# A change to a kernel

A Trainium2 kernel in raw Bass. Each change is traced through the code before it is run; then its result is given, and at the end why.

## The inputs

From the reference program:

~~~python
kernel_name = 'mk_xattn_ffn_d1_seqx_r4_4c352e'
~~~

The reference program's inputs, by name, type and shape:

~~~text
x: float32 [4, 512, 512]
ctx_1024: float32 [4, 512, 256]
L0_xattn_Wq: float32 [128, 256]
L0_xattn_bq: float32 [128]
L0_xattn_Wk: float32 [128, 256]
L0_xattn_bk: float32 [128]
L0_ffn_W_up: float32 [512, 512]
L0_ffn_W_down: float32 [512, 512]
L0_ffn_W_gate: float32 [8, 512]
L0_ffn_W_expert: float32 [512, 512]
~~~

## The kernel

This version passes the check below. Lines that stand in the diff are not repeated here, as marked.

~~~python
from contextlib import ExitStack
import concourse.bass as bass
from concourse import mybir
ALU = mybir.AluOpType
ACT = mybir.ActivationFunctionType
AX = mybir.AxisListType
F32 = mybir.dt.float32
# ... lines 8 to 14 stand in the diff
    KT = D // P
    L = LT * P
# ... lines 17 to 22 stand in the diff
        return es.enter_context(nc.sbuf_tensor(name, shape, dt))
    def bank(name):
        return es.enter_context(nc.psum_tensor(name, [P, 512], F32))
    def sem(name):
        return es.enter_context(nc.semaphore(name))
    with es:
        x_sb = sb("x_sb", [P, LT, D])
        xT_sb = sb("xT_sb", [P, KT, L])
        xT_hi = sb("xT_hi", [P, KT, L], PART)
        xT_lo = sb("xT_lo", [P, KT, L], PART)
        ctx_sb = sb("ctx_sb", [P, CT, L])
        ctx_hi = sb("ctx_hi", [P, CT, L], PART)
        ctx_lo = sb("ctx_lo", [P, CT, L], PART)
        qk_hi = sb("qk_hi", [P, 2, L], PART)
        qk_lo = sb("qk_lo", [P, 2, L], PART)
        attn = sb("attn", [P, KT, D])
        attnT_hi = sb("attnT_hi", [P, KT, D], PART)
        attnT_lo = sb("attnT_lo", [P, KT, D], PART)
        x2 = sb("x2", [P, LT, D])
        y = sb("y", [P, LT, D])
        yT_hi = sb("yT_hi", [P, KT, L], PART)
        yT_lo = sb("yT_lo", [P, KT, L], PART)
        hT_hi = sb("hT_hi", [P, KT, L], PART)
        hT_lo = sb("hT_lo", [P, KT, L], PART)
        base = sb("base", [P, LT, D])
        out_sb = sb("out_sb", [P, LT, D])
        wqk = sb("wqk", [P, CT, 2, H])
        wqk_hi = sb("wqk_hi", [P, CT, 2, H], PART)
        wqk_lo = sb("wqk_lo", [P, CT, 2, H], PART)
        bias = sb("bias", [P, 2])
        bias_scaled = sb("bias_scaled", [P, 2])
        wgate = sb("wgate", [P, KT, E])
        wgate_hl = sb("wgate_hl", [P, KT, 2, E], PART)
        wexp = sb("wexp", [P, KT, D])
        wexp_hi = sb("wexp_hi", [P, KT, D], PART)
        wexp_lo = sb("wexp_lo", [P, KT, D], PART)
        wup = sb("wup", [P, KT, D])
        wup_hi = sb("wup_hi", [P, KT, D], PART)
        wup_lo = sb("wup_lo", [P, KT, D], PART)
        wdown = sb("wdown", [P, KT, D])
        wdown_hi = sb("wdown_hi", [P, KT, D], PART)
        wdown_lo = sb("wdown_lo", [P, KT, D], PART)
        identity = sb("identity", [P, P])
        minus_half = sb("minus_half", [P, LT])
# ... lines 67 to 74 stand in the diff
        rstd1 = sb("rstd1", [P, LT])
        stats2 = sb("stats2", [P, LT, 6])
        mean_var2 = sb("mean_var2", [P, LT, 2])
        mean2 = sb("mean2", [P, LT])
        var2 = sb("var2", [P, LT])
        rstd2 = sb("rstd2", [P, LT])
        logits = sb("logits", [P, LT, E])
        top = sb("top", [P, LT, 8])
        top_one = sb("top_one", [P, LT])
        neg_top = sb("neg_top", [P, LT])
        top_exp = sb("top_exp", [P, LT, 2])
        top_sum = sb("top_sum", [P, LT])
        top_inv = sb("top_inv", [P, LT])
        top_prob = sb("top_prob", [P, LT, 2])
        route = sb("route", [P, LT])
        small = [bank("small0"), bank("small1")]
        turned = [bank("turned0"), bank("turned1")]
        big = [bank(f"big{i}") for i in range(4)]
        ctx_in, x_in, xT_in = sem("ctx_in"), sem("x_in"), sem("xT_in")
        wqk_in, wexp_in, wup_in, wdown_in = sem("wqk_in"), sem("wexp_in"), sem("wup_in"), sem("wdown_in")
        out_stored = [sem(f"out_stored{t}") for t in range(LT)]
        identity_ready = sem("identity_ready")
        wqk_hi_ready, wqk_split = sem("wqk_hi_ready"), sem("wqk_split")
        wexp_hi_ready, wexp_split = sem("wexp_hi_ready"), sem("wexp_split")
        wup_hi_ready, wup_split = sem("wup_hi_ready"), sem("wup_split")
        wdown_hi_ready, wdown_split = sem("wdown_hi_ready"), sem("wdown_split")
        ctx_hi_ready, ctx_split = sem("ctx_hi_ready"), sem("ctx_split")
        xT_hi_ready, xT_split = sem("xT_hi_ready"), sem("xT_split")
        proj_ready = sem("proj_ready")
        qk_hi_ready, qk_split = sem("qk_hi_ready"), sem("qk_split")
# ... lines 105 to 111 stand in the diff
            sem("stats1_ready"), sem("mean1_ready"), sem("var1_ready"), sem("rstd1_ready"))
        mix_ready = sem("mix_ready")
        x2_ready, stats2_ready, mean2_ready = sem("x2_ready"), sem("stats2_ready"), sem("mean2_ready")
        var2_ready, rstd2_ready, y_ready = sem("var2_ready"), sem("rstd2_ready"), sem("y_ready")
        gate_ready, logits_ready, top_ready, neg_top_ready = (
            sem("gate_ready"), sem("logits_ready"), sem("top_ready"), sem("neg_top_ready"))
        top_exp_ready, top_inv_ready, top_prob_ready, route_ready = (
            sem("top_exp_ready"), sem("top_inv_ready"), sem("top_prob_ready"), sem("route_ready"))
# ... lines 120 to 125 stand in the diff
            with eng.Fori(1, B - 1) as b:
                body(b, False, False)
            body(B - 1, False, True)
# ... lines 129 to 136 stand in the diff
            sp.dma_start(wgate[:], WgateT).then_inc(wexp_in, 16)
            sp.dma_start(wup[:], WupT).then_inc(wup_in, 16)
# ... lines 139 to 145 stand in the diff
                    sp.wait_ge(x2_ready, b * LT + LT)
                    sp.dma_start(x_sb[:], x[b + 1]).then_inc(x_in, 16)
                for t in range(LT):
                    sp.wait_ge(out_ready, b * LT + t + 1)
                    sp.dma_start(out[b, :, t, :], out_sb[:, t, :]).then_inc(out_stored[t], 16)
            over_batches(sp, body)
            for t in range(LT):
                sp.wait_ge(out_stored[t], B * 16)
        @block.tensor
        def _(pe):
            def product(bank_out, lhs_hi, lhs_lo, rhs_hi, rhs_lo, n):
                for k in range(n):
                    pe.matmul(bank_out, lhs_hi(k), rhs_hi(k), start=(k == 0), stop=False)
                    pe.matmul(bank_out, lhs_hi(k), rhs_lo(k), start=False, stop=False)
# ... lines 160 to 166 stand in the diff
            def energies(b, tiles):
# ... lines 168 to 177 stand in the diff
                    mm = pe.transpose(turned[n % 2][:, k * P:(k + 1) * P], src[:, k * P:(k + 1) * P], identity[:])
                mm.then_inc(turned_ready, 1)
            def turn_attn(b, tiles, first=False):
                for m in tiles:
                    if m >= 2 or not first:
                        pe.wait_ge(turned_split, b * (KT + LT) + m - 1)
                    pe.wait_ge(attn_ready, b * KT + m + 1)
                    turn(m, attn[:, m, :])
            def turn_y(b, t):
                pe.wait_ge(turned_split, b * (KT + LT) + KT + t - 1)
                pe.wait_ge(y_ready, b * LT + t + 1)
                turn(KT + t, y[:, t, :])
            def mix(b, t, first):
                if t == 0:
                    pe.wait_ge(turned_split, b * (KT + LT) + KT)
                    pe.wait_ge(xT_split, b + 1)
                if not first:
                    pe.wait_ge(out_ready, b * LT + t + 1 - LT)
# ... lines 196 to 222 stand in the diff
            def down(b, t, first):
                if first and t == 0:
                    pe.wait_ge(wdown_split, 1)
                if t == 0:
                    pe.wait_ge(hT_split, b * KT + KT)
                rows = slice(t * P, t * P + P)
                product(big[t][:], lambda k: hT_hi[:, k, rows], lambda k: hT_lo[:, k, rows],
                        lambda k: wdown_hi[:, k, :], lambda k: wdown_lo[:, k, :], KT).then_inc(down_ready, 1)
            pe.wait_ge(wqk_split, 1)
            project(0)
            energies(0, range(KT))
            pe.wait_ge(identity_ready, 2)
            turn_attn(0, range(KT), first=True)
            def body(b, first, last):
                mix(b, 0, first)
                mix(b, 1, first)
                mix(b, 2, first)
# ... lines 240 to 262 stand in the diff
                    turn_attn(b + 1, (0, 1))
                down(b, 2, first)
                if not last:
                    turn_attn(b + 1, (2, 3))
                down(b, 3, first)
            over_batches(pe, body)
        @block.scalar
        def _(act):
            def qk_high(b):
                for i in range(2):
                    act.wait_ge(proj_ready, b * 2 + i + 1)
                    nc.scalar.activation(qk_hi[:, i, :], small[1 - i][:], ACT.Identity,
                                         bias=bias_scaled[:, i:i + 1]).then_inc(qk_hi_ready, 1)
# ... lines 276 to 282 stand in the diff
                nc.scalar.copy(to[:, :, t * P:(t + 1) * P],
                               turned[n % 2][:].rearrange("p (k c) -> p k c", k=KT)).then_inc(turned_hi_ready, 1)
            def gate_exp(b, t):
                act.wait_ge(neg_top_ready, b * LT + t + 1)
                nc.scalar.activation(top_exp[:, t, :], top[:, t, 0:2], ACT.Exp, bias=neg_top[:, t:t + 1],
                                     scale=1 / W_SCALE, accum_out=top_sum[:, t:t + 1]).then_inc(top_exp_ready, 1)
# ... lines 289 to 319 stand in the diff
                relu_high(b, 1)
                relu_high(b, 2)
# ... lines 322 to 327 stand in the diff
                        turned_high(b + 1, m, attnT_hi, m)
# ... lines 329 to 338 stand in the diff
                    dve.wait_ge(proj_ready, b * 2)
                nc.vector.tensor_copy(ctx_hi[:], ctx_sb[:]).then_inc(ctx_hi_ready, 1)
            def xT_high(b):
                dve.wait_ge(xT_in, b * 16 + 16)
                nc.vector.tensor_copy(xT_hi[:], xT_sb[:]).then_inc(xT_hi_ready, 1)
            def qk_low(b):
                for i in range(2):
                    dve.wait_ge(qk_hi_ready, b * 2 + i + 1)
                    nc.vector.scalar_tensor_tensor(out=qk_lo[:, i, :], in0=small[1 - i][:], scalar=bias_scaled[:, i:i + 1],
                                                   in1=qk_hi[:, i, :], op0=ALU.add, op1=ALU.subtract).then_inc(qk_split, 1)
# ... lines 349 to 371 stand in the diff
                nc.vector.tensor_tensor(lo[:, :, cols], turned[n % 2][:].rearrange("p (k c) -> p k c", k=KT),
                                        hi[:, :, cols], ALU.subtract).then_inc(turned_split, 1)
            def variance1(b):
                dve.wait_ge(x_in, b * 16 + 16)
                nc.vector.bn_stats(stats1[:, 0, :], x_sb[:, 0, :]).then_inc(stats1_ready, 1)
                for t in range(1, LT):
                    dve.wait_ge(stats1_ready, b * LT + t)
                    nc.vector.bn_stats(stats1[:, t, :], x_sb[:, t, :]).then_inc(stats1_ready, 1)
                    nc.vector.bn_aggr(mean_var1[:, t - 1, :], stats1[:, t - 1, :]).then_inc(mean1_ready, 1)
                dve.wait_ge(stats1_ready, b * LT + LT)
                dve.wait_ge(mean1_ready, b * LT + LT - 1)
                nc.vector.tensor_scalar(var1[:, 0:LT - 1], mean_var1[:, 0:LT - 1, 1], EPS, A_SCALE**2,
                                        ALU.add, ALU.mult).then_inc(var1_ready, 1)
                nc.vector.bn_aggr(mean_var1[:, LT - 1, :], stats1[:, LT - 1, :]).then_inc(mean1_ready, 1)
                dve.wait_ge(mean1_ready, b * LT + LT)
                nc.vector.tensor_scalar(var1[:, LT - 1:LT], mean_var1[:, LT - 1, 1:2], EPS, A_SCALE**2,
                                        ALU.add, ALU.mult).then_inc(var1_ready, 1)
            def residual(b, t):
                dve.wait_ge(mix_ready, b * LT + t + 1)
                if t == 0:
                    dve.wait_ge(rstd1_ready, b + 1)
                nc.vector.scalar_tensor_tensor(out=x2[:, t, :], in0=big[t][:], scalar=rstd1[:, t:t + 1], in1=x_sb[:, t, :],
                                               op0=ALU.mult, op1=ALU.add).then_inc(x2_ready, 1)
                dve.wait_ge(x2_ready, b * LT + t + 1)
                nc.vector.bn_stats(stats2[:, t, :], x2[:, t, :]).then_inc(stats2_ready, 1)
                dve.wait_ge(stats2_ready, b * LT + t + 1)
                nc.vector.tensor_scalar(mean2[:, t:t + 1], stats2[:, t, 1:2], stats2[:, t, 4:5], 0.5,
                                        ALU.add, ALU.mult).then_inc(mean2_ready, 1)
                nc.vector.bn_aggr(mean_var2[:, t, :], stats2[:, t, :]).then_inc(mean2_ready, 1)
                dve.wait_ge(mean2_ready, (b * LT + t + 1) * 2)
                nc.vector.tensor_scalar(var2[:, t:t + 1], mean_var2[:, t, 1:2], EPS, None, ALU.add).then_inc(var2_ready, 1)
            def norm_y(b, t):
                dve.wait_ge(rstd2_ready, b * LT + t + 1)
                nc.vector.tensor_scalar(y[:, t, :], x2[:, t, :], mean2[:, t:t + 1], rstd2[:, t:t + 1],
# ... lines 406 to 412 stand in the diff
                nc.vector.max(top[:, t, :], logits[:, t, :]).then_inc(top_ready, 1)
# ... lines 414 to 420 stand in the diff
                nc.vector.tensor_scalar(top_prob[:, t, :], top_exp[:, t, :], top_inv[:, t:t + 1], 1 / W_SCALE,
                                        ALU.mult, ALU.mult).then_inc(top_prob_ready, 1)
                dve.wait_ge(top_prob_ready, b * LT + t + 1)
# ... lines 424 to 430 stand in the diff
                nc.vector.scalar_tensor_tensor(out=hT_lo[:, f, :], in0=big[f][:], scalar=0.0, in1=hT_hi[:, f, :],
# ... lines 432 to 455 stand in the diff
                residual(b, 2)
                norm_y(b, 1)
                turned_low(b, KT + 0, yT_hi, yT_lo, 0)
                residual(b, 3)
                norm_y(b, 2)
                turned_low(b, KT + 1, yT_hi, yT_lo, 1)
# ... lines 462 to 483 stand in the diff
                relu_low(b, 1)
                if not last:
                    xT_high(b + 1)
# ... lines 487 to 497 stand in the diff
                    turned_low(b + 1, 0, attnT_hi, attnT_lo, 0)
                    turned_low(b + 1, 1, attnT_hi, attnT_lo, 1)
                finish(b, 2)
                if not last:
                    turned_low(b + 1, 2, attnT_hi, attnT_lo, 2)
                    turned_low(b + 1, 3, attnT_hi, attnT_lo, 3)
                finish(b, 3)
            over_batches(dve, body)
        @block.gpsimd
        def _(pool):
            nc.gpsimd.memset(identity[:], 0.0).then_inc(identity_ready, 1)
            pool.wait_ge(identity_ready, 1)
            nc.gpsimd.affine_select(out=identity[:], in_=identity[:], compare_op=ALU.not_equal, fill=1.0, base=0,
# ... lines 511 to 519 stand in the diff
            def power1(b):
                pool.wait_ge(var1_ready, b * 2 + 2)
                nc.gpsimd.tensor_tensor(rstd1[:], var1[:], minus_half[:], ALU.pow).then_inc(rstd1_ready, 1)
# ... lines 523 to 536 stand in the diff
def kernel(**inputs):
    import numpy as np
    import concourse.bacc as bacc
    from concourse.bass_utils import run_bass_kernel_spmd
    def tiled(a, rows, cols):
        return np.ascontiguousarray(a.reshape(rows, P, cols).transpose(1, 0, 2))
    x = np.asarray(inputs["x"])
    ctx = np.asarray(inputs["ctx_1024"])
    B, L, D = x.shape
    C = ctx.shape[2]
    wq, wk = np.asarray(inputs["L0_xattn_Wq"]), np.asarray(inputs["L0_xattn_Wk"])
    wg = np.asarray(inputs["L0_ffn_W_gate"])
    arrays = {
        "x": np.stack([tiled(x[b], L // P, D) for b in range(B)]),
        "xT": np.stack([tiled(x[b].T, D // P, L) for b in range(B)]),
        "ctxT": np.stack([tiled(ctx[b].T, C // P, L) for b in range(B)]),
        "WqkT": np.ascontiguousarray(np.stack([tiled(wq.T, C // P, wq.shape[0]), tiled(wk.T, C // P, wk.shape[0])], axis=2)),
        "bqk": np.ascontiguousarray(np.stack([np.asarray(inputs["L0_xattn_bq"]), np.asarray(inputs["L0_xattn_bk"])], axis=1)),
        "WupT": tiled(np.asarray(inputs["L0_ffn_W_up"]).T, D // P, D),
        "WdownT": tiled(np.asarray(inputs["L0_ffn_W_down"]).T, D // P, D),
        "Wexpert": tiled(np.asarray(inputs["L0_ffn_W_expert"]), D // P, D),
        "WgateT": tiled(wg.T, D // P, wg.shape[0]),
    }
    nc = bacc.Bacc("TRN2", target_bir_lowering=False, num_devices=1)
    args = [nc.dram_tensor(f"in_{name}", a.shape, mybir.dt.from_np(a.dtype), kind="ExternalInput").ap()
            for name, a in arrays.items()]
    args.append(nc.dram_tensor("out", (B, P, L // P, D), F32, kind="ExternalOutput").ap())
    build(nc, *args)
    r = run_bass_kernel_spmd(nc, [{f"in_{name}": a for name, a in arrays.items()}], core_ids=[0])
    got = np.asarray(r.results[0]["out"]).reshape(B, P, L // P, D)
    return np.ascontiguousarray(got.transpose(0, 2, 1, 3)).reshape(B, L, D)
~~~

## The check

Each version is built for the chip and then run in the instruction-level simulator with its race detector on. The run must end, and the outputs must be finite and agree with the reference within bounds. A version can fail by a data race, a semaphore race, a deadlock, NaN or inf, wrong values, a read of memory that it has not written, or a refusal by the build. The simulator fills memory that was never written with NaN and refuses most reads of bytes that still belong to an earlier tile.

## Change 1, to the kernel above

~~~diff
--- before.py
+++ after.py
@@ -8,7 +8,6 @@
 PART = mybir.dt.float16
 P = 128
 W_SCALE = 2.0**4
-A_SCALE = 2.0**10
 EPS = 1e-5
 def build(nc, x, xT, ctxT, WqkT, bqk, WupT, WdownT, Wexpert, WgateT, out):
     B, _, LT, D = x.shape
@@ -17,6 +16,7 @@
     CT = ctxT.shape[2]
     H = WqkT.shape[3]
     E = WgateT.shape[2]
+    A_SCALE = float(D)
     assert D == L and H == P and E == 8
     es = ExitStack()
     def sb(name, shape, dt=F32):
@@ -67,8 +67,8 @@
         neg_max = sb("neg_max", [P, KT])
         row_max = sb("row_max", [P, KT])
         row_sum = sb("row_sum", [P, KT])
-        row_scale = sb("row_scale", [P, KT])
         row_mean = sb("row_mean", [P, KT])
+        row_inv = sb("row_inv", [P, KT])
         stats1 = sb("stats1", [P, LT, 6])
         mean_var1 = sb("mean_var1", [P, LT, 2])
         var1 = sb("var1", [P, LT])
@@ -105,7 +105,7 @@
         energy_ready = sem("energy_ready")
         max_ready, neg_max_ready = sem("max_ready"), sem("neg_max_ready")
         exp_ready = sem("exp_ready")
-        row_scale_ready, row_mean_ready = sem("row_scale_ready"), sem("row_mean_ready")
+        row_mean_ready, row_inv_ready = sem("row_mean_ready"), sem("row_inv_ready")
         attn_ready = sem("attn_ready")
         turned_ready, turned_hi_ready, turned_split = sem("turned_ready"), sem("turned_hi_ready"), sem("turned_split")
         stats1_ready, mean1_ready, var1_ready, rstd1_ready = (
@@ -120,6 +120,10 @@
         expert_ready, base_ready = sem("expert_ready"), sem("base_ready")
         up_ready, hT_hi_ready, hT_split = sem("up_ready"), sem("hT_hi_ready"), sem("hT_split")
         down_ready, out_ready = sem("down_ready"), sem("out_ready")
+        def energy_bank(b, m):
+            return big[m] if isinstance(b, int) and b == 0 else small[m % 2]
+        def expert_bank(t, last):
+            return small[0] if last and t == LT - 1 else big[t]
         block = es.enter_context(nc.Block())
         def over_batches(eng, body):
             body(0, True, False)
@@ -129,8 +133,6 @@
         @block.sync
         def _(sp):
             sp.dma_start(ctx_sb[:], ctxT[0]).then_inc(ctx_in, 16)
-            sp.dma_start(wqk[:], WqkT).then_inc(wqk_in, 16)
-            sp.dma_start(bias[:], bqk).then_inc(wqk_in, 16)
             sp.dma_start(xT_sb[:], xT[0]).then_inc(xT_in, 16)
             sp.dma_start(x_sb[:], x[0]).then_inc(x_in, 16)
             sp.dma_start(wexp[:], Wexpert).then_inc(wexp_in, 16)
@@ -139,7 +141,7 @@
             sp.dma_start(wdown[:], WdownT).then_inc(wdown_in, 16)
             def body(b, first, last):
                 if not last:
-                    sp.wait_ge(ctx_split, b + 1)
+                    sp.wait_ge(ctx_split, b * CT + CT)
                     sp.dma_start(ctx_sb[:], ctxT[b + 1]).then_inc(ctx_in, 16)
                     sp.wait_ge(xT_split, b + 1)
                     sp.dma_start(xT_sb[:], xT[b + 1]).then_inc(xT_in, 16)
@@ -160,7 +162,7 @@
                     mm = pe.matmul(bank_out, lhs_lo(k), rhs_hi(k), start=False, stop=(k == n - 1))
                 return mm
             def project(b):
-                pe.wait_ge(ctx_split, b + 1)
+                pe.wait_ge(ctx_split, b * CT + CT)
                 for i in range(2):
                     product(small[1 - i][:], lambda c: wqk_hi[:, c, i, :], lambda c: wqk_lo[:, c, i, :],
                             lambda c: ctx_hi[:, c, :], lambda c: ctx_lo[:, c, :], CT).then_inc(proj_ready, 1)
@@ -168,10 +170,10 @@
                 for m in tiles:
                     if m == 0:
                         pe.wait_ge(qk_split, b * 2 + 2)
-                    if m >= 2:
+                    if m >= 2 and energy_bank(b, m) is small[m % 2]:
                         pe.wait_ge(exp_ready, b * KT + m - 1)
                     rows = slice(m * P, m * P + P)
-                    product(small[m % 2][:], lambda k: qk_hi[:, 0, rows], lambda k: qk_lo[:, 0, rows],
+                    product(energy_bank(b, m)[:], lambda k: qk_hi[:, 0, rows], lambda k: qk_lo[:, 0, rows],
                             lambda k: qk_hi[:, 1, :], lambda k: qk_lo[:, 1, :], 1).then_inc(energy_ready, 1)
             def turn(n, src):
                 for k in range(KT):
@@ -196,27 +198,33 @@
                 rows = slice(t * P, t * P + P)
                 product(big[t][:], lambda k: xT_hi[:, k, rows], lambda k: xT_lo[:, k, rows],
                         lambda k: attnT_hi[:, k, :], lambda k: attnT_lo[:, k, :], KT).then_inc(mix_ready, 1)
-            def expert(b, t, first):
+            def expert(b, t, first, last):
                 if first and t == 0:
                     pe.wait_ge(wexp_split, 2)
                 pe.wait_ge(turned_split, b * (KT + LT) + KT + t + 1)
-                if t >= 1:
-                    pe.wait_ge(logits_ready, b * LT + t)
+                if t >= 2:
+                    pe.wait_ge(logits_ready, b * LT + t - 1)
                 rows = slice(t * P, t * P + P)
-                g = small[0][:, 0:2 * E]
+                g = small[t % 2][:, 0:2 * E]
                 for k in range(KT):
                     pe.matmul(g, yT_hi[:, k, rows], wgate_hl[:, k, :, :].rearrange("p a e -> p (a e)"),
                               start=(k == 0), stop=False)
                     mm = pe.matmul(g[:, 0:E], yT_lo[:, k, rows], wgate_hl[:, k, 0, :],
                                    start=False, stop=(k == KT - 1))
                 mm.then_inc(gate_ready, 1)
-                pe.wait_ge(x2_ready, b * LT + t + 1)
-                product(big[t][:], lambda k: yT_hi[:, k, rows], lambda k: yT_lo[:, k, rows],
+                if expert_bank(t, last) is big[t]:
+                    pe.wait_ge(x2_ready, b * LT + t + 1)
+                else:
+                    pe.wait_ge(logits_ready, b * LT + t)
+                product(expert_bank(t, last)[:], lambda k: yT_hi[:, k, rows], lambda k: yT_lo[:, k, rows],
                         lambda k: wexp_hi[:, k, :], lambda k: wexp_lo[:, k, :], KT).then_inc(expert_ready, 1)
-            def up(b, f, first):
+            def up(b, f, first, last):
                 if first and f == 0:
                     pe.wait_ge(wup_split, 1)
-                pe.wait_ge(base_ready, b * LT + f + 1)
+                if expert_bank(f, last) is big[f]:
+                    pe.wait_ge(base_ready, b * LT + f + 1)
+                else:
+                    pe.wait_ge(x2_ready, b * LT + f + 1)
                 rows = slice(f * P, f * P + P)
                 product(big[f][:], lambda k: wup_hi[:, k, rows], lambda k: wup_lo[:, k, rows],
                         lambda k: yT_hi[:, k, :], lambda k: yT_lo[:, k, :], KT).then_inc(up_ready, 1)
@@ -240,23 +248,27 @@
                 turn_y(b, 0)
                 mix(b, 3, first)
                 turn_y(b, 1)
-                expert(b, 0, first)
+                expert(b, 0, first, last)
                 turn_y(b, 2)
-                expert(b, 1, first)
+                expert(b, 1, first, last)
                 turn_y(b, 3)
-                expert(b, 2, first)
-                expert(b, 3, first)
-                if not last:
+                expert(b, 2, first, last)
+                if not last:
+                    expert(b, 3, first, last)
                     pe.wait_ge(logits_ready, b * LT + LT)
                     project(b + 1)
-                up(b, 0, first)
-                up(b, 1, first)
-                up(b, 2, first)
+                else:
+                    pe.wait_ge(turned_split, b * (KT + LT) + KT + LT)
+                up(b, 0, first, last)
+                up(b, 1, first, last)
+                up(b, 2, first, last)
                 if not last:
                     energies(b + 1, (0, 1))
-                up(b, 3, first)
+                up(b, 3, first, last)
                 if not last:
                     energies(b + 1, (2, 3))
+                else:
+                    expert(b, 3, first, last)
                 down(b, 0, first)
                 down(b, 1, first)
                 if not last:
@@ -276,7 +288,7 @@
             def exps(b, tiles):
                 for m in tiles:
                     act.wait_ge(neg_max_ready, b * KT + m + 1)
-                    nc.scalar.activation(attn[:, m, :], small[m % 2][:], ACT.Exp, bias=neg_max[:, m:m + 1],
+                    nc.scalar.activation(attn[:, m, :], energy_bank(b, m)[:], ACT.Exp, bias=neg_max[:, m:m + 1],
                                          scale=1 / W_SCALE**2, accum_out=row_sum[:, m:m + 1]).then_inc(exp_ready, 1)
             def turned_high(b, n, to, t):
                 act.wait_ge(turned_ready, b * (KT + LT) + n + 1)
@@ -289,31 +301,37 @@
             def relu_high(b, f):
                 act.wait_ge(up_ready, b * KT + f + 1)
                 nc.scalar.activation(hT_hi[:, f, :], big[f][:], ACT.Relu).then_inc(hT_hi_ready, 1)
-            def weight_high(arrived, n, hi, w, ready):
+            def weight_high(arrived, n, hi, w, ready, done):
                 act.wait_ge(arrived, n)
-                nc.scalar.mul(hi, w, W_SCALE).then_inc(ready, 1)
-            weight_high(wqk_in, 32, wqk_hi[:], wqk[:], wqk_hi_ready)
+                nc.scalar.mul(w, w, W_SCALE).then_inc(ready, 1)
+                act.wait_ge(ready, done + 1)
+                nc.scalar.copy(hi, w).then_inc(ready, 1)
+            act.dma_start(wqk[:], WqkT).then_inc(wqk_in, 16)
+            act.dma_start(bias[:], bqk).then_inc(wqk_in, 16)
+            act.wait_ge(wqk_in, 32)
+            nc.scalar.mul(wqk_hi[:], wqk[:], W_SCALE).then_inc(wqk_hi_ready, 1)
             nc.scalar.mul(bias_scaled[:], bias[:], W_SCALE).then_inc(wqk_hi_ready, 1)
             act.wait_ge(wqk_hi_ready, 2)
             qk_high(0)
             exps(0, range(KT))
-            weight_high(wexp_in, 32, wexp_hi[:], wexp[:], wexp_hi_ready)
-            nc.scalar.mul(wgate_hl[:, :, 0, :], wgate[:], W_SCALE).then_inc(wexp_hi_ready, 1)
+            weight_high(wexp_in, 32, wgate_hl[:, :, 0, :], wgate[:], wexp_hi_ready, 0)
+            weight_high(wexp_in, 32, wexp_hi[:], wexp[:], wexp_hi_ready, 2)
             for m in range(KT):
                 turned_high(0, m, attnT_hi, m)
             def body(b, first, last):
                 if first:
-                    weight_high(wup_in, 16, wup_hi[:], wup[:], wup_hi_ready)
+                    weight_high(wup_in, 16, wup_hi[:], wup[:], wup_hi_ready, 0)
                 turned_high(b, KT + 0, yT_hi, 0)
                 turned_high(b, KT + 1, yT_hi, 1)
+                turned_high(b, KT + 2, yT_hi, 2)
                 gate_exp(b, 0)
-                turned_high(b, KT + 2, yT_hi, 2)
+                turned_high(b, KT + 3, yT_hi, 3)
+                if first:
+                    weight_high(wdown_in, 16, wdown_hi[:], wdown[:], wdown_hi_ready, 0)
                 gate_exp(b, 1)
-                turned_high(b, KT + 3, yT_hi, 3)
                 gate_exp(b, 2)
-                gate_exp(b, 3)
-                if first:
-                    weight_high(wdown_in, 16, wdown_hi[:], wdown[:], wdown_hi_ready)
+                if not last:
+                    gate_exp(b, 3)
                 if not last:
                     qk_high(b + 1)
                 relu_high(b, 0)
@@ -322,6 +340,8 @@
                 if not last:
                     exps(b + 1, (0, 1))
                 relu_high(b, 3)
+                if last:
+                    gate_exp(b, 3)
                 if not last:
                     exps(b + 1, (2, 3))
                     for m in range(KT):
@@ -329,10 +349,6 @@
             over_batches(act, body)
         @block.vector
         def _(dve):
-            def weight_low(hi_ready, n, lo, w, hi, ready):
-                dve.wait_ge(hi_ready, n)
-                nc.vector.scalar_tensor_tensor(out=lo, in0=w, scalar=W_SCALE, in1=hi,
-                                               op0=ALU.mult, op1=ALU.subtract).then_inc(ready, 1)
             def ctx_high(b):
                 dve.wait_ge(ctx_in, b * 16 + 16)
                 if not isinstance(b, int) or b > 0:
@@ -349,23 +365,20 @@
             def maxima(b, tiles):
                 for m in tiles:
                     dve.wait_ge(energy_ready, b * KT + m + 1)
-                    nc.vector.tensor_reduce(row_max[:, m:m + 1], small[m % 2][:], AX.X, ALU.max).then_inc(max_ready, 1)
+                    nc.vector.tensor_reduce(row_max[:, m:m + 1], energy_bank(b, m)[:], AX.X, ALU.max).then_inc(max_ready, 1)
                     dve.wait_ge(max_ready, b * KT + m + 1)
                     nc.vector.tensor_scalar(neg_max[:, m:m + 1], row_max[:, m:m + 1], -1 / W_SCALE**2, None,
                                             ALU.mult).then_inc(neg_max_ready, 1)
             def normalize(b, tiles):
                 for m in tiles:
                     dve.wait_ge(exp_ready, b * KT + m + 1)
-                    nc.vector.reciprocal(row_scale[:, m:m + 1], row_sum[:, m:m + 1]).then_inc(row_scale_ready, 1)
-                    dve.wait_ge(row_scale_ready, b * KT * 2 + 2 * m + 1)
-                    nc.vector.tensor_scalar(row_scale[:, m:m + 1], row_scale[:, m:m + 1], A_SCALE, None,
-                                            ALU.mult).then_inc(row_scale_ready, 1)
-                    dve.wait_ge(row_scale_ready, b * KT * 2 + 2 * m + 2)
-                    nc.vector.tensor_scalar(row_mean[:, m:m + 1], row_sum[:, m:m + 1], row_scale[:, m:m + 1], 1.0 / D,
-                                            ALU.mult, ALU.mult).then_inc(row_mean_ready, 1)
+                    nc.vector.tensor_scalar(row_mean[:, m:m + 1], row_sum[:, m:m + 1], 1.0 / D, None,
+                                            ALU.mult).then_inc(row_mean_ready, 1)
                     dve.wait_ge(row_mean_ready, b * KT + m + 1)
-                    nc.vector.tensor_scalar(attn[:, m, :], attn[:, m, :], row_scale[:, m:m + 1], row_mean[:, m:m + 1],
-                                            ALU.mult, ALU.subtract).then_inc(attn_ready, 1)
+                    nc.vector.reciprocal(row_inv[:, m:m + 1], row_mean[:, m:m + 1]).then_inc(row_inv_ready, 1)
+                    dve.wait_ge(row_inv_ready, b * KT + m + 1)
+                    nc.vector.tensor_scalar(attn[:, m, :], attn[:, m, :], row_mean[:, m:m + 1], row_inv[:, m:m + 1],
+                                            ALU.subtract, ALU.mult).then_inc(attn_ready, 1)
             def turned_low(b, n, hi, lo, t):
                 dve.wait_ge(turned_hi_ready, b * (KT + LT) + n + 1)
                 cols = slice(t * P, (t + 1) * P)
@@ -406,7 +419,7 @@
                                         ALU.subtract, ALU.mult).then_inc(y_ready, 1)
             def gate(b, t):
                 dve.wait_ge(gate_ready, b * LT + t + 1)
-                nc.vector.tensor_reduce(logits[:, t, :], small[0][:, 0:2 * E].rearrange("p (a e) -> p e a", a=2),
+                nc.vector.tensor_reduce(logits[:, t, :], small[t % 2][:, 0:2 * E].rearrange("p (a e) -> p e a", a=2),
                                         AX.X, ALU.add).then_inc(logits_ready, 1)
                 dve.wait_ge(logits_ready, b * LT + t + 1)
                 nc.vector.tensor_reduce(top_one[:, t:t + 1], logits[:, t, :], AX.X, ALU.max).then_inc(top_ready, 1)
@@ -414,7 +427,7 @@
                 dve.wait_ge(top_ready, (b * LT + t + 1) * 2)
                 nc.vector.tensor_scalar(neg_top[:, t:t + 1], top_one[:, t:t + 1], -1 / W_SCALE, None,
                                         ALU.mult).then_inc(neg_top_ready, 1)
-            def routed(b, t):
+            def routed(b, t, last):
                 dve.wait_ge(top_exp_ready, b * LT + t + 1)
                 nc.vector.reciprocal(top_inv[:, t:t + 1], top_sum[:, t:t + 1]).then_inc(top_inv_ready, 1)
                 dve.wait_ge(top_inv_ready, b * LT + t + 1)
@@ -424,7 +437,7 @@
                 nc.vector.tensor_reduce(route[:, t:t + 1], top_prob[:, t, :], AX.X, ALU.add).then_inc(route_ready, 1)
                 dve.wait_ge(route_ready, b * LT + t + 1)
                 dve.wait_ge(expert_ready, b * LT + t + 1)
-                nc.vector.scalar_tensor_tensor(out=base[:, t, :], in0=big[t][:], scalar=route[:, t:t + 1], in1=x2[:, t, :],
+                nc.vector.scalar_tensor_tensor(out=base[:, t, :], in0=expert_bank(t, last)[:], scalar=route[:, t:t + 1], in1=x2[:, t, :],
                                                op0=ALU.mult, op1=ALU.add).then_inc(base_ready, 1)
             def relu_low(b, f):
                 dve.wait_ge(hT_hi_ready, b * KT + f + 1)
@@ -432,24 +445,27 @@
                                                op0=ALU.max, op1=ALU.subtract).then_inc(hT_split, 1)
             def finish(b, t):
                 dve.wait_ge(down_ready, b * LT + t + 1)
+                dve.wait_ge(base_ready, b * LT + t + 1)
                 if not isinstance(b, int) or b > 0:
                     dve.wait_ge(out_stored[t], b * 16)
                 nc.vector.scalar_tensor_tensor(out=out_sb[:, t, :], in0=big[t][:], scalar=1 / W_SCALE**2, in1=base[:, t, :],
                                                op0=ALU.mult, op1=ALU.add).then_inc(out_ready, 1)
             ctx_high(0)
-            weight_low(wqk_hi_ready, 2, wqk_lo[:], wqk[:], wqk_hi[:], wqk_split)
+            dve.wait_ge(ctx_hi_ready, 1)
+            nc.vector.tensor_tensor(ctx_lo[:, 0, :], ctx_sb[:, 0, :], ctx_hi[:, 0, :], ALU.subtract).then_inc(ctx_split, 1)
+            dve.wait_ge(wqk_hi_ready, 2)
+            nc.vector.scalar_tensor_tensor(out=wqk_lo[:], in0=wqk[:], scalar=W_SCALE, in1=wqk_hi[:],
+                                           op0=ALU.mult, op1=ALU.subtract).then_inc(wqk_split, 1)
             xT_high(0)
             qk_low(0)
-            variance1(0)
-            maxima(0, (0, 1))
-            normalize(0, (0, 1))
-            maxima(0, (2, 3))
-            normalize(0, (2, 3))
+            maxima(0, range(KT))
+            normalize(0, range(KT))
             for m in range(KT):
                 turned_low(0, m, attnT_hi, attnT_lo, m)
-            weight_low(wexp_hi_ready, 2, wexp_lo[:], wexp[:], wexp_hi[:], wexp_split)
-            weight_low(wexp_hi_ready, 2, wgate_hl[:, :, 1, :], wgate[:], wgate_hl[:, :, 0, :], wexp_split)
+            variance1(0)
             def body(b, first, last):
+                if not last:
+                    ctx_high(b + 1)
                 residual(b, 0)
                 residual(b, 1)
                 norm_y(b, 0)
@@ -462,22 +478,16 @@
                 norm_y(b, 3)
                 gate(b, 0)
                 turned_low(b, KT + 2, yT_hi, yT_lo, 2)
-                if first:
-                    weight_low(wup_hi_ready, 1, wup_lo[:], wup[:], wup_hi[:], wup_split)
-                if not last:
-                    ctx_high(b + 1)
-                routed(b, 0)
                 gate(b, 1)
+                routed(b, 0, last)
                 turned_low(b, KT + 3, yT_hi, yT_lo, 3)
-                routed(b, 1)
                 gate(b, 2)
-                routed(b, 2)
-                gate(b, 3)
-                routed(b, 3)
-                if not last:
+                routed(b, 1, last)
+                routed(b, 2, last)
+                if not last:
+                    gate(b, 3)
+                    routed(b, 3, last)
                     qk_low(b + 1)
-                if first:
-                    weight_low(wdown_hi_ready, 1, wdown_lo[:], wdown[:], wdown_hi[:], wdown_split)
                 relu_low(b, 0)
                 if not last:
                     variance1(b + 1)
@@ -487,11 +497,15 @@
                 relu_low(b, 2)
                 if not last:
                     maxima(b + 1, (0, 1))
-                    normalize(b + 1, (0, 1))
                 relu_low(b, 3)
                 if not last:
-                    maxima(b + 1, (2, 3))
-                    normalize(b + 1, (2, 3))
+                    maxima(b + 1, (2,))
+                    normalize(b + 1, (0,))
+                    maxima(b + 1, (3,))
+                    normalize(b + 1, (1, 2, 3))
+                else:
+                    gate(b, 3)
+                    routed(b, 3, last)
                 finish(b, 0)
                 finish(b, 1)
                 if not last:
@@ -511,9 +525,14 @@
                                     pattern=[[-1, P]], channel_multiplier=1).then_inc(identity_ready, 1)
             nc.gpsimd.memset(minus_half[:], -0.5).then_inc(identity_ready, 1)
             pool.wait_ge(identity_ready, 3)
-            def ctx_low(b):
+            def ctx_low(b, tiles):
                 pool.wait_ge(ctx_hi_ready, b + 1)
-                nc.gpsimd.tensor_tensor(ctx_lo[:], ctx_sb[:], ctx_hi[:], ALU.subtract).then_inc(ctx_split, 1)
+                for c in tiles:
+                    nc.gpsimd.tensor_tensor(ctx_lo[:, c, :], ctx_sb[:, c, :], ctx_hi[:, c, :],
+                                            ALU.subtract).then_inc(ctx_split, 1)
+            def weight_low(hi_ready, n, lo, w, hi, ready):
+                pool.wait_ge(hi_ready, n)
+                nc.gpsimd.tensor_tensor(lo, w, hi, ALU.subtract).then_inc(ready, 1)
             def xT_low(b):
                 pool.wait_ge(xT_hi_ready, b + 1)
                 nc.gpsimd.tensor_tensor(xT_lo[:], xT_sb[:], xT_hi[:], ALU.subtract).then_inc(xT_split, 1)
@@ -523,14 +542,21 @@
             def power2(b, t):
                 pool.wait_ge(var2_ready, b * LT + t + 1)
                 nc.gpsimd.tensor_tensor(rstd2[:, t:t + 1], var2[:, t:t + 1], minus_half[:, 0:1], ALU.pow).then_inc(rstd2_ready, 1)
-            ctx_low(0)
+            ctx_low(0, range(1, CT))
             xT_low(0)
             power1(0)
+            weight_low(wexp_hi_ready, 4, wgate_hl[:, :, 1, :], wgate[:], wgate_hl[:, :, 0, :], wexp_split)
+            weight_low(wexp_hi_ready, 4, wexp_lo[:], wexp[:], wexp_hi[:], wexp_split)
             def body(b, first, last):
                 for t in range(LT):
                     power2(b, t)
-                if not last:
-                    ctx_low(b + 1)
+                if first:
+                    weight_low(wup_hi_ready, 2, wup_lo[:], wup[:], wup_hi[:], wup_split)
+                if not last:
+                    ctx_low(b + 1, range(CT))
+                if first:
+                    weight_low(wdown_hi_ready, 2, wdown_lo[:], wdown[:], wdown_hi[:], wdown_split)
+                if not last:
                     power1(b + 1)
                     xT_low(b + 1)
             over_batches(pool, body)
~~~

### Trace

**Step 1. The hunks in order.**
- `A_SCALE` becomes `float(D)`. `row_scale` is replaced by `row_inv`, and its semaphore likewise.
- `energy_bank` puts batch 0 energies in `big[m]` and later batches in `small[m % 2]`.
- `expert_bank` puts tile 3 of the last batch in `small[0]`.
- The `wqk` and `bias` DMAs move from SP to ACT.
- `ctx_split` counts CT increments per batch.
- PE: the gate bank is `small[t % 2]`, the waits in `expert` and `up` change, and the last batch runs `expert(3)` after `up(3)`.
- ACT: `weight_high` scales in place and then copies. `gate_exp` is reordered.
- DVE: `weight_low` leaves, `normalize` is rewritten, the body is reordered, and `finish` gains a `base_ready` wait.
- Pool: `ctx_low` runs per tile, and `weight_low` is added.

**Step 2. `ctx_split` with two incrementing engines.** In batch 0, DVE writes `ctx_lo[:, 0, :]` (+1) and Pool writes tiles 1..CT-1 (+CT-1). PE and SP wait for CT, the full sum, so the order of increments is immaterial. Could batch 1 increments fill in for a missing one? Pool's `ctx_low(1)` needs `ctx_hi_ready` 2. That comes from `ctx_high(1)`, which waits for `ctx_in` 32 and `proj_ready` 2. SP issues that DMA only after CT, and PE projects only after CT, so no substitution is possible. The same waits protect `ctx_sb`, `ctx_hi` and `ctx_lo` from early overwriting. DVE reads `ctx_hi` after `dve.wait_ge(ctx_hi_ready, 1)`.

**Step 3. `ctx_high(b + 1)` at the head of the DVE body.** Can it block for ever? SP in body b waits first for `ctx_split` b*CT+CT, already reached by `project(b)`. SP's previous body ended on `out_ready` values from `finish(b-1, 3)`, which stands earlier on DVE. The DMA therefore arrives.

**Step 4. Weights.** For wexp/wgate, `wexp_hi_ready` runs: gate mul 1, wait 1, copy 2, expert mul 3, wait 3, copy 4. Pool waits for 4, then makes two increments; PE waits for `wexp_split` 2. For wup and wdown: mul 1, copy 2, Pool waits 2, PE waits 1. The ACT in-place read after write carries a semaphore wait. Values: w becomes 16w, hi is fp16(16w), lo is 16w - hi, which equals the old result. `wqk` is not scaled in place, and DVE still multiplies by `W_SCALE`, so scaling happens once. All Pool operands are SBUF, which GpSimd may access. `wqk_in` 32 covers both ACT-issued DMAs in full.

**Step 5. Pool order at start.** `power1(0)` waits for `var1_ready` 2 from `variance1(0)`, now behind DVE's four `turned_low(0, m)`. Those need ACT `turned_high`, PE `turn` and `identity_ready` 2, the last issued by Pool long before. None needs `wexp_lo`, which Pool makes after `power1(0)`. PE needs `wexp_split` first in `expert(0, 0)`. There is no cycle.

**Step 6. Batch 0 energies in `big`.** The `exp_ready` wait is skipped, with four separate banks. Does `mix(0, t)` overwrite an energy still being read? `mix` at t=0 waits for `turned_split` 4. That count follows `attn_ready` 4, each after `exp_ready`, each after `neg_max_ready`. Both readers are finished. For b>=1, m=2 waits for `exp_ready` b*4+1 and m=3 for b*4+2, freeing `small[0]` and `small[1]`. In both the Fori and body 0, `b + 1` selects `small` on all three engines.

**Step 7. Gate banks.** t=0 and t=1 take `small[0]` and `small[1]`, last read by qk work (b=0) or exps (b>=1), all behind `turned_split`. t=2 waits for `logits_ready` b*4+1, so gate 0 has read `small[0]`. t=3 waits for b*4+2, so gate 1 has read `small[1]`. `project(b+1)` waits for b*4+4. DVE reads one bank while PE writes the other, so no PSUM collision arises.

**Step 8. Last batch.** The product of `expert(3)` goes to `small[0]` after `logits_ready` b*4+3, so gate 2 has read it. Its gate result sits in `small[1]`, so the start flag, which per the Trainium skill's PSUM page clears a whole bank's bits, harms nothing. `up(3)` writes `big[3]` after `x2_ready` b*4+4, the last read of the mix result. `up(0)` reads all yT columns; the former cover was `expert(3)`, and now `pe.wait_ge(turned_split, ... + KT + LT)` supplies it. `up(0..2)` wait for `base_ready` +1..+3 from `routed(0..2)`. `routed(3)` reads the same `expert_bank`. `finish` reads `base[:, 3]` after `base_ready` +4.

**Step 9. Progress through the body.** DVE runs gate0, low2, gate1, routed0, low3, gate2, routed1, routed2, gate3, routed3. ACT runs high0, high1, high2, exp0, high3, (wdown), exp1, exp2, exp3. PE runs expert0, turn2, expert1, turn3, expert2, expert3. gate1 needs expert1, which needs low1: done. low3 needs high3, which follows exp0, needing gate0: done. expert2 needs low2: done. expert3 needs low3: done. `qk_low(b+1)` needs `ctx_low(b+1)`, behind power2 and wup on Pool, both available. In the last batch DVE does the relu_lows, then gate3; ACT the relu_highs, then exp3; PE up0..3, then expert3. These orders agree.

**Step 10. Softmax order for b+1.** DVE: maxima 0,1, relu_low 3, maxima 2, normalize 0, maxima 3, normalize 1..3. Energy 2 needs exp 0 and energy 3 needs exp 1, both on ACT before `relu_high(3)`. Normalize 0 needs exp 0 only. Nothing waits on something later.

**Step 11. Arithmetic of `normalize`.** `row_mean` = s/D, `row_inv` = D/s, result (e - s/D)*D/s = D·e/s - 1. The old form was A·e/s - A/D, equal for A=D. `var1` is scaled by A_SCALE squared, so `rstd1` carries 1/D and cancels it. Magnitude is at most D, and a [P, 512] bank bounds D at 512, within fp16. Each DVE read of a fresh statistic has its wait (`row_mean_ready`, `row_inv_ready`).

**Step 12. Removed waits and reuse.** The old gate chain through `logits_ready` b*LT+t is covered in step 7. `row_sum` of the next batch is written only after the earlier attn was normalised and turned. `variance1(0)` reads `x_sb` before SP may reload it at `x2_ready` 4.

**Step 13. Weighing.** No fault was found. The riskiest new access is the last batch's `expert(3)` product in `small[0]`, closed by `pe.wait_ge(logits_ready, b * LT + t)`. Next is the yT read by `up(0)`, closed by the added `turned_split` wait. The forecast is a pass, with residual risk in the mixed-engine `ctx_split` count and in omitted lines.

Verdict before the run: it passes the check (chance of passing: 88 in 100).

### Result

The version passed the check.

## Why change 1 passed

A near version failed with a data race:

~~~text
RaceCondition: Single-core race (core 0)
READ(base) without proper synchronization with prior op WRITE(base) which is DVE instruction #422, but this READ is only synchronized with DVE instructions through #421.
[cut]
~~~

From that version to this one:

~~~diff
--- before.py
+++ after.py
@@ -446,4 +446,5 @@
             def finish(b, t):
                 dve.wait_ge(down_ready, b * LT + t + 1)
+                dve.wait_ge(base_ready, b * LT + t + 1)
                 if not isinstance(b, int) or b > 0:
                     dve.wait_ge(out_stored[t], b * 16)
~~~

The easiest place to break is the last batch's `base[:, 3, :]`. Elsewhere `up(f)` waits on `base_ready` before writing `big[f]`, so `down_ready` also implied that `base` was written. For tile 3 of the last batch `expert_bank` returns `small[0]`, and `up` waits only on `x2_ready`. `down_ready` then says nothing about `routed(b, 3, last)`, which on DVE comes after `relu_low(b, 3)`.

The line that holds it is `dve.wait_ge(base_ready, b * LT + t + 1)` in `finish`; at t=3 it asks for b*4+4, the increment attached to that write. Without it, the message reports a READ of `base` ordered only through DVE #421, with the WRITE at #422. Likely #421 is the `route` reduction, which `routed` waits for, #422 is the `base` write, and the read is `finish(b, 3)`.

The rule comes from the message: DVE program order is not accepted as synchronization. The Trainium skill's VectorE page agrees that a same-engine read after write needs a semaphore. It also reports that one intervening DVE op removed the stale read it measured. `finish(b, 0)` to `finish(b, 2)` intervene here, so harm on a chip from the near version is uncertain; not run.

The trace in hindsight. Step 8 decided it: it noted that `up(3)` writes `big[3]` after `x2_ready` and closed `finish` with `base_ready` +4, which recounts to b*4+4. Step 13 ranked the `small[0]` product and the yT read as riskiest and left out the `base` read, the one place where a run shows a failure. The pass settles, for the simulator, its two residual doubts: the mixed-engine `ctx_split` count and the omitted lines.

To carry over. When a PE wait on one tile is swapped because its result moves to another bank, check every later reader that relied on that wait transitively, including a reader on the same DVE that wrote the data, and find the semaphore wait that now covers it.
